# A change to a kernel

A Trainium2 kernel in raw Bass. Each change is traced through the code before it is run; then its result is given, and at the end why.

## The inputs

From the reference program:

~~~python
kernel_name = 'mk_early_fusion_embed_d1_tok_img256_r4_35f27a'
~~~

The reference program's inputs, by name, type and shape:

~~~text
x: float32 [8, 64, 64, 3]
x_txt: int32 [8, 512]
fside_BS_continuous_positions: float32 [8, 512]
L0_tok_fc0_w: float32 [3, 64]
L0_tok_fc0_b: float32 [64]
L0_tok_w1r: float32 [4, 64, 64, 16, 16]
L0_tok_w1i: float32 [4, 64, 64, 16, 16]
L0_tok_w2r: float32 [4, 64, 64, 16, 16]
L0_tok_w2i: float32 [4, 64, 64, 16, 16]
L0_tok_pw_w: float32 [4, 64, 64]
L0_tok_pw_b: float32 [4, 64]
L0_tok_gamma: float32 [4, 64]
L0_tok_beta: float32 [4, 64]
L0_tok_fc1_w: float32 [64, 128]
L0_tok_fc1_b: float32 [128]
L0_tok_fc2_w: float32 [128, 1]
L0_tok_fc2_b: float32 [1]
L0_txt_emb: float32 [64, 64]
L0_txt_locality_shapes: float32 [64, 4]
L0_txt_w1: float32 [128, 64, 7]
L0_txt_b1: float32 [128]
L0_txt_w2: float32 [64, 128, 5]
L0_txt_b2: float32 [64]
L0_txt_w3: float32 [1, 64, 3]
L0_txt_b3: float32 [1]
L0_txt_multiscale_widths: float32 [4]
L0_txt_scale_weights: float32 [4]
L0_attn_A_diag: float32 [64]
L0_attn_G_diag: float32 [64]
L0_attn_dt: float32 [64]
L0_attn_Bmat: float32 [64, 64, 2]
L0_attn_Cmat: float32 [64, 64, 2]
L0_attn_D: float32 [64]
L0_ffn_router_w1: float32 [64, 32]
L0_ffn_router_b1: float32 [32]
L0_ffn_router_w2: float32 [32, 6]
L0_ffn_router_b2: float32 [6]
L0_ffn_expert_w1: float32 [6, 64, 64]
L0_ffn_expert_b1: float32 [6, 64]
L0_ffn_expert_w2: float32 [6, 64, 64]
L0_ffn_expert_b2: float32 [6, 64]
L0_ffn_expert_w3: float32 [6, 64, 64]
L0_ffn_expert_b3: float32 [6, 64]
~~~

## The kernel

This version passes the check below. Parts that the changes do not touch are left out, as marked.

~~~python
from contextlib import ExitStack
import concourse.bass as bass
from concourse import mybir
import numpy as np
F32 = mybir.dt.float32
I32 = mybir.dt.int32
ALU = mybir.AluOpType
ACT = mybir.ActivationFunctionType
AX_X = mybir.AxisListType.X
P = 128
B, BP = 8, 4
X = Y = 64
C = D = 64
LAYERS = 4
KX, KY = 32, 16
PX = X * Y
NPAIR = X // 2
S = 512
ST = S // P
SCALES = 4
L = X + S
TILES = B * L // P
TT = B * ST
T = 32
CH = L // T
# ... lines 26 to 38 stand in the diff
AT, WIDTH = {}, {}
for _tile, _cols in TILES_OF_CONSTANTS.items():
    _n = 0
    for _name, _w in _cols:
        AT[_name] = (_tile, _n, _n + _w)
        _n += _w
# ... lines 45 to 60 stand in the diff
        def sb(name, shape, dt=F32):
            return ctx.enter_context(nc.sbuf_tensor(name, shape, dt))
        def sem(name):
# ... lines 64 to 71 stand in the diff
        tv = sb("tv", [P, 12, TT])
        posb = sb("posb", [P, S])
        xd = sb("xd", [P, S])
        eb = sb("eb", [P, 2, 1024])
        rb = sb("rb", [P, 2, 1024])
        kb = sb("kb", [P, 2 * S])
        basis = sb("basis", [P, S])
        ampr = sb("ampr", [P, 2, D])
        fieldt = sb("fieldt", [D, S])
        cst = sb("cst", [P, WIDTH["main"]])
        lcst = sb("lcst", [P, 131])
# ... lines 83 to 103 stand in the diff
        conv2_act = sem("conv2_act"); ctx_mm = sem("ctx_mm"); emb_mm = sem("emb_mm"); emb_out = sem("emb_out")
        tvec = sem("tvec"); tact = sem("tact")
        tail_in = sem("tail_in"); text_in = sem("text_in")
        pos_in = sem("pos_in"); z_done = sem("z_done"); r_done = sem("r_done"); squared = sem("squared")
        exp_done = sem("exp_done"); sin_done = sem("sin_done"); product = sem("product"); e_free = sem("e_free")
        summed = sem("summed"); field_mm = sem("field_mm"); field_sb = sem("field_sb"); field_tr = sem("field_tr")
# ... lines 110 to 116 stand in the diff
        z_in = [sem(f"z_in{i}") for i in range(4)]
        i1_mm = sem("i1_mm"); ys_ready = sem("ys_ready"); y_in = [sem(f"y_in{i}") for i in range(NY)]
        o_mm = sem("o_mm"); o_stats = sem("o_stats"); o_act = sem("o_act"); bn_dve = sem("bn_dve")
        bn_mm = sem("bn_mm"); bn_act = sem("bn_act")
        fc1_mm = sem("fc1_mm"); fc1_act = sem("fc1_act"); fc2_mm = sem("fc2_mm"); fc0_act = sem("fc0_act"); bn_rs = sem("bn_rs"); ft_ready = sem("ft_ready")
        img_in = sem("img_in")
        ln_dve = sem("ln_dve"); ln_act = sem("ln_act"); tp_mm = sem("tp_mm"); tp_out = sem("tp_out")
        pw_mm = sem("pw_mm"); pw_out = sem("pw_out"); bu_mm = sem("bu_mm"); bu_out = sem("bu_out")
        st_mm = sem("st_mm"); st_out = sem("st_out"); cy_mm = sem("cy_mm"); cy_out = sem("cy_out")
        fx_mm = sem("fx_mm"); fx_out = sem("fx_out"); ao_mm = sem("ao_mm"); ao_out = sem("ao_out")
        tp2_mm = sem("tp2_mm"); tp2_out = sem("tp2_out")
        rh_mm = sem("rh_mm"); rh_act = sem("rh_act"); lg_mm = sem("lg_mm"); gate = sem("gate")
        gate_act = sem("gate_act"); gt_mm = sem("gt_mm"); gt_out = sem("gt_out")
        e1_mm = sem("e1_mm"); e1_act = sem("e1_act"); e2_mm = sem("e2_mm"); e2_act = sem("e2_act")
        gb_mm = sem("gb_mm"); gb_out = sem("gb_out"); e3_mm = sem("e3_mm"); res = sem("res")
        stored = sem("stored")
        toki = ab1[:, 0:1024].bitcast(I32)
        oh = [ab1[:, 1024 + 520 * i:1024 + 520 * (i + 1)] for i in range(2)]
        g1 = [ab1[:, 2064 + 516 * i:2064 + 516 * (i + 1)] for i in range(2)]
# ... lines 136 to 141 stand in the diff
        sx4 = sx.rearrange("p (g c j) -> p g c j", c=CH, j=T)
        mp = hb1[:, 2 * B * L:2 * B * L + (T + 1) * P].rearrange("p (k n) -> p k n", n=P)
        cy = hb1[:, 14336:14336 + 16 * CH].rearrange("p (g c) -> p g c", c=CH)
        mrow = hb1[:, 14700:14828]
        co = hb1[:, 14832:14860]
        un = sp1[:, 0:TILES * D].rearrange("p (t d) -> p t d", d=D)
        w1 = sp1[:, 2304:4608].rearrange("p (t d) -> p t d", d=D)
        h2 = sp1[:, 4608:6912].rearrange("p (t d) -> p t d", d=D)
# ... lines 150 to 156 stand in the diff
        gs = wr1[:, 1728:1728 + 12 * TILES].rearrange("p (k t) -> p k t", t=TILES)
        gates = wr1[:, 2200:2416].rearrange("p (t e) -> p t e", e=E)
        rh = [stage[0:33, 512 * i:512 * (i + 1)] for i in range(2)]
# ... lines 160 to 164 left out
            return v.unsqueeze(2).to_broadcast([P, v.shape[1], n])
        def spectrum_parts(ky):
# ... lines 167 to 174 stand in the diff
                eng.wait_ge(s_act, 8 * l + n // 2)
        block = ctx.enter_context(nc.Block())
        @block.sync
        def _(sp):
            sp.dma_start(csts["text"], ctext).then_inc(text_in, 16)
            for b in range(B):
                if b >= 2:
                    sp.wait_ge(onehot, b - 1)
                sp.dma_start(toki[:, 512 * (b % 2):512 * (b % 2 + 1)], toks[b:b + 1, :].to_broadcast([P, S])
                             ).then_inc(toks_in, 16)
                sp.wait_ge(toks_in, 16 * (b + 1))
                if b == 0:
                    sp.dma_start(cst[:, :], cmain).then_inc(const_in, 16)
            for bp in range(BP):
                if bp >= 2:
                    sp.wait_ge(fc0_mm, 8 * (bp - 1))
                sp.dma_start(xin[bp % 2], xs[bp]).then_inc(x_in, 16)
                sp.wait_ge(x_in, 16 * (bp + 1))
            with sp.Fori(0, LAYERS) as l:
                def weights(n):
                    used = sp.snap(32 * l + n + 1)
                    sp.wait_ge(mix_mm, used)
                    sp.wait_ge(const_in, 16)
                    sp.dma_start(wring[:, n % NW, :], wspec[bass.ds(2 * KY * l + n, 1)].rearrange("l p n -> (l p) n")
# ... lines 199 to 244 stand in the diff
                             w1t[:, ST * b:ST * (b + 1), :]).then_inc(stored, 16)
                sp.dma_start(out[b, 0:X, :], w1t[64 * (b % 2):64 * (b % 2) + 64, TT + b // 2, :]).then_inc(stored, 16)
            sp.wait_ge(stored, 32 * B)
        @block.gpsimd
        def _(pool):
# ... lines 250 to 258 left out
            with pool.Fori(0, LAYERS) as l:
                def unit_sum(m):
                    e, t = eb[:, m % 2, :], m // 2
                    pool.wait_ge(product, 16 * l + m + 1)
                    if m % 2 == 0:
                        pool.wait_ge(field_mm, 8 * l + t + 1)
                        G(basis[:, :], e[:, 0:S], e[:, S:2 * S], ALU.add).then_inc(e_free, 1)
                        nc.gpsimd.tensor_copy(ampr[:, t % 2, :], amps[:, bass.ds(8 * l + t, 1), :].rearrange("p a d -> p (a d)")
                                              ).then_inc(pstep, 1)
                    else:
                        G(e[:, 0:S], e[:, 0:S], e[:, S:2 * S], ALU.add).then_inc(pstep, 1)
                        pool.wait_ge(pstep, 16 * l + 2 * t + 2)
                        G(basis[:, :], basis[:, :], e[:, 0:S], ALU.add).then_inc(summed, 1)
                for m in range(UNITS):
                    pool.wait_ge(z_done, 16 * l + m + 1)
                    G(eb[:, m % 2, :], eb[:, m % 2, :], eb[:, m % 2, :], ALU.mult).then_inc(squared, 1)
                    if m == NW:
                        pool.wait_ge(h_ready, 16 * l + 16)
                        pool.dma_start(lcst[:, :], lconst[bass.ds(l, 1)].rearrange("l p n -> (l p) n")).then_inc(lc_in, 16)
# ... lines 278 to 281 left out
        def _(dve):
# ... lines 283 to 290 left out
            for b in range(B):
# ... lines 292 to 300 left out
                if b >= 1:
                    dve.wait_ge(emb_mm, b)
                    V.tensor_copy(embt[:, ST * (b - 1):ST * b, :],
                                  banks[6][:, 0:ST * 68].rearrange("p (t e) -> p t e", e=68)).then_inc(emb_out, 1)
            dve.wait_ge(emb_mm, B)
            V.tensor_copy(embt[:, ST * (B - 1):ST * B, :],
                          banks[6][:, 0:ST * 68].rearrange("p (t e) -> p t e", e=68)).then_inc(emb_out, 1)
            dve.wait_ge(emb_out, B)
            lp = [embt[:, :, 64 + k] for k in range(4)]
            cen, ph, absw, amp, cxs = tv[:, 0], tv[:, 1], tv[:, 2], tv[:, 3], tv[:, 4]
# ... lines 311 to 327 left out
            def basis_part(l, stage_name, step, chained):
                m, part = AT_STEP.get((stage_name, step), (0, ""))
                t, e, r = m // 2, eb[:, m % 2, :], rb[:, m % 2, :]
                def chain(ins):
                    chained[0] += 1
                    ins.then_inc(dstep, 1)
# ... lines 334 to 351 stand in the diff
                    chain(ins)
                if "r" in part:
                    chain(V.tensor_copy(kb[:, :].bitcast(I32), r))
                    V.tensor_tensor(r, r, kb[:, :].bitcast(I32), ALU.subtract).then_inc(r_done, 1)
                if "p" in part and m:
                    e, r = eb[:, (m - 1) % 2, :], rb[:, (m - 1) % 2, :]
                    dve.wait_ge(exp_done, 16 * l + m)
                    dve.wait_ge(sin_done, 16 * l + m)
                    for k in range(2):
                        s = 2 * ((m - 1) % 2) + k
                        ins = V.scalar_tensor_tensor(out=e[:, S * k:S * (k + 1)], in0=e[:, S * k:S * (k + 1)],
                                                     scalar=sw2[:, s:s + 1], in1=r[:, S * k:S * (k + 1)],
                                                     op0=ALU.mult, op1=ALU.mult)
# ... lines 365 to 387 stand in the diff
                    basis_part(l, "out", q, chained)
                dve.wait_ge(o_stats, 32 * l + 32)
# ... lines 390 to 393 left out
                V.tensor_tensor(bn[:, 2:4], bn[:, 0:2], banks[0][:, 0:2], ALU.add)
                V.tensor_tensor(bn[:, 4:5], m, om, ALU.subtract).then_inc(bn_dve, 1)
# ... lines 396 to 400 left out
                V.tensor_tensor(bn[:, 8:9], bn[:, 5:6], bn[:, 6:7], ALU.add).then_inc(bn_dve, 1)
# ... lines 402 to 404 left out
                V.tensor_tensor(bn[:, 11:12], bn[:, 10:11], lcst[:, 129:130], ALU.mult).then_inc(bn_rs, 1)
                dve.wait_ge(bn_rs, 2 * l + 1)
                V.tensor_tensor(bn[:, 12:13], bn[:, 11:12], bn[:, 7:8], ALU.mult).then_inc(bn_rs, 1)
                dve.wait_ge(bn_rs, 2 * l + 2)
# ... lines 409 to 420 stand in the diff
                link(V.tensor_tensor(dst, src, bc(lnv[:, 1], D), ALU.subtract))
                link(V.tensor_tensor(tmp, dst, dst, ALU.mult))
                link(V.reduce_sum(lnv[:, 2], tmp, AX_X))
                V.tensor_scalar(lnv[:, 3], lnv[:, 2], 1.0 / D, EPS, ALU.mult, ALU.add).then_inc(ln_dve, 1)
# ... lines 425 to 428 left out
            agd = c("agd")
# ... lines 430 to 449 left out
            lo, hi = slice(0, 64), slice(64, 128)
# ... lines 451 to 454 left out
            V.tensor_scalar(mp[:, 1, 0:64], c("eye2"), o(10), None, ALU.mult)
            V.tensor_scalar(mp[:, 1, 64:128], c("eye2"), o(11), None, ALU.mult)
            V.tensor_scalar(mrow[:, 0:64], c("eye2"), o(12), None, ALU.mult)
            V.tensor_scalar(mrow[:, 64:128], c("eye2"), o(13), None, ALU.mult).then_inc(pw_out, 1)
# ... lines 459 to 461 left out
            dve.wait_ge(img_in, 16 * B)
            dve.wait_ge(field_out, B)
            layer_norm(tok[:, :, :], un, w1, 2)
            link(V.tensor_tensor(w1, un, c("dvec").unsqueeze(1).to_broadcast([P, TILES, D]), ALU.mult))
# ... lines 466 to 506 left out
            for rank in range(2):
                top = (p1, p2)[rank]
                eq, sel, nxt = gv[:, 3 * rank], gv[:, 3 * rank + 1], gv[:, 3 * rank + 2]
# ... lines 510 to 526 left out
            V.tensor_tensor(gates, gv[:, 0], gv[:, 3], ALU.add).then_inc(gate, 1)
# ... lines 528 to 530 left out
            for n in range(9):
# ... lines 532 to 541 left out
                V.tensor_tensor(w1t[:, 4 * n:4 * n + 4, :], banks[6 + n % 2][:, 0:256].rearrange("p (t d) -> p t d", d=D),
                                h2[:, 4 * n:4 * n + 4, :], ALU.add).then_inc(res, 1)
        @block.scalar
        def _(act):
            A = nc.scalar.activation
            act.wait_ge(text_in, 16)
            act.wait_ge(pad0, 2)
            for b in range(B):
# ... lines 550 to 553 left out
                A(g1[i][:, 2:2 + S], banks[i][:, :], ACT.Gelu, bias=c("cb1")).then_inc(conv1_act, 1)
# ... lines 555 to 557 left out
                A(g2[i][:, 1:1 + S], banks[2 + i][0:64, :], ACT.Gelu, bias=c("cb2", slice(0, 64))).then_inc(conv2_act, 1)
            act.wait_ge(ctx_mm, B)
            act.wait_ge(emb_out, B)
            A(tv[:, 4], banks[7][:, 0:TT], ACT.Sigmoid, bias=c("cb3")).then_inc(tact, 1)
            A(tv[:, 11], embt[:, :, 66], ACT.Sigmoid).then_inc(tact, 1)
            act.wait_ge(tvec, 1)
            for n in range(32):
                xg, bp = n % 8, n // 8
                act.wait_ge(fc0_mm, n + 1)
                A(hbuf[:, bp, 512 * xg:512 * (xg + 1)], banks[2 + n % 4][:, :], ACT.Identity,
                  bias=c("fc0_b")).then_inc(fc0_act, 1)
            act.wait_ge(fc0_act, 32)
            nc.scalar.copy(bn[:, 14:15], c("fc0_b")).then_inc(h_ready, 16)
# ... lines 571 to 580 stand in the diff
                act.wait_ge(field_mm, 8 * l + 4 * i + 5)
                A(fieldt[:, :], banks[7][0:64, :], ACT.Copy).then_inc(field_sb, 1)
            def field_tokens(l, i):
                act.wait_ge(field_tr, 2 * l + i + 1)
# ... lines 585 to 624 stand in the diff
                field_down(l, 1)
                act.wait_ge(bn_dve, 6 * l + 6)
                act.wait_ge(o_act, 32 * l + 32)
                for g in range(16):
                    px = hbuf[:, :, 256 * g:256 * (g + 1)]
                    A(px, px, ACT.Gelu, scale=bn[:, 11:12], bias=bn[:, 13:14]).then_inc(h_ready, 1)
                    if g == 2:
                        field_tokens(l, 1)
# ... lines 633 to 641 stand in the diff
            act.wait_ge(ln_dve, 1)
            A(lnv[:, 4], lnv[:, 3], ACT.Sqrt).then_inc(ln_act, 1)
            for m in range(18):
                act.wait_ge(bu_mm, m + 1)
                A(sx[:, 512 * m:512 * (m + 1)], banks[4 + m % 2][:, :], ACT.Copy, scale=co[:, 0:1]).then_inc(bu_out, 1)
            act.wait_ge(ln_dve, 3)
            A(lnv[:, 4], lnv[:, 3], ACT.Sqrt).then_inc(ln_act, 1)
            for n in range(9):
# ... lines 650 to 654 left out
                A(rh[n % 2][0:32, :], banks[4 + n % 2][0:32, :], ACT.Relu, bias=c("rb1", slice(0, 32))).then_inc(rh_act, 1)
            act.wait_ge(gate, 1)
            A(pr, lg, ACT.Exp).then_inc(gate_act, 1)
            act.wait_ge(gate, 2)
            A(gs[:, 7], gs[:, 6], ACT.Exp).then_inc(gate_act, 1)
            for n in range(9):
                for k in range(EP):
# ... lines 662 to 665 left out
                    A(hb0[n % 2][:, 512 * k:512 * (k + 1)], banks[m % 2][:, :], ACT.Relu,
                      bias=c("eb1", lo=k, n=1)).then_inc(e1_act, 1)
                for k in range(EP):
# ... lines 669 to 672 left out
                    A(hb2[n % 2][:, 512 * k:512 * (k + 1)], banks[2 + m % 2][:, :], ACT.Relu,
                      bias=c("eb2", lo=k, n=1)).then_inc(e2_act, 1)
        @block.tensor
        def _(pe):
            mm, tr = nc.tensor.matmul, nc.tensor.transpose
# ... lines 678 to 707 left out
            for n in range(32):
                xg, bp = n % 8, n // 8
                if xg == 0:
                    pe.wait_ge(x_in, 16 * (bp + 1))
# ... lines 712 to 721 left out
            def field_transpose(l, i):
                pe.wait_ge(field_sb, 2 * l + i + 1)
                for pt in range(ST):
                    ins = mm(banks[7][:, D * pt:D * (pt + 1)], fieldt[:, P * pt:P * (pt + 1)], c("ident", slice(0, D), n=D),
                             start=True, stop=True)
                ins.then_inc(field_tr, 1)
            def basis_part(l, stage_name, step):
                m, part = AT_STEP.get((stage_name, step), (0, ""))
                if "p" in part and m < UNITS and m % 2 and m >= 3:
                    field(l, (m - 3) // 2)
            with pe.Fori(0, LAYERS) as l:
# ... lines 733 to 757 stand in the diff
                        ins = mm(banks[4 + ky % 2][:, P * bp:P * (bp + 1)], abuf[:, ky, P * bp:P * (bp + 1)],
                                 c("dft_x"), start=True, stop=True)
                    ins.then_inc(f2_mm, 1)
                def inverse_x(ky):
                    pe.wait_ge(z_in[ky % 4], 16 * (4 * l + ky // 4 + 1))
                    if ky >= 2:
# ... lines 764 to 771 stand in the diff
                            pe.wait_ge(zs_ready, 16 * l + ky - 1)
                        for half in range(2):
                            n = 2 * ky + half
                            pe.wait_ge(w_in[n % NW], 16 * (2 * KY // NW * l + n // NW + 1))
                            for k in range(4 * half, 4 * half + 4):
# ... lines 777 to 789 stand in the diff
                for q in range(32):
# ... lines 791 to 803 stand in the diff
                field(l, 2 * ST - 1)
# ... lines 805 to 829 stand in the diff
            pe.wait_ge(ln_dve, 2)
            for g in range(9):
                if g >= 4:
                    pe.wait_ge(tp_out, g - 3)
                for k in range(4):
                    ins = tr(banks[g % 4][0:64, P * k:P * (k + 1)], un[:, 4 * g + k, :], c("ident"))
# ... lines 836 to 844 left out
            mm(banks[0][:, 0:288], mp[:, 1, :], sx4[:, :, :, 0], start=True, stop=True).then_inc(st_mm, 1)
            with pe.Fori(1, T - 1) as j:
                pe.wait_ge(st_out, j)
                mm(banks[0][:, 0:288], mp[:, 1, :], sx4[:, :, :, bass.ds(j, 1)], start=True, stop=True).then_inc(st_mm, 1)
            for ch in range(2, CH):
                pe.wait_ge(cy_out, ch - 1)
                mm(banks[4][:, 0:16], mp[:, T, :], cy[:, :, ch - 1], start=True, stop=True).then_inc(cy_mm, 1)
            pe.wait_ge(cy_out, CH - 1)
            pe.wait_ge(st_out, T - 1)
            for j in range(T):
                if j >= 4:
                    pe.wait_ge(fx_out, j - 3)
                mm(banks[j % 4][:, 0:16 * (CH - 1)], mp[:, j + 1, :], cy[:, :, 1:CH], start=True, stop=True).then_inc(fx_mm, 1)
# ... lines 858 to 932 left out
def spectra():
    th = 2 * np.pi / X
    x = np.arange(X)
    ky = np.arange(KY)
    kx = np.concatenate([np.arange(16), np.arange(48, 64)])
    dft_y = np.zeros((2, Y, 2, 2, KY))
# ... lines 939 to 959 left out
def kernel(**inputs):
# ... lines 961 to 963 left out
    tk = {k[7:]: v for k, v in a.items() if k.startswith("L0_tok_")}
# ... lines 965 to 969 left out
    def put(name, v, row=0, col=0):
        v = v.reshape(v.shape[0], -1)
        tile, lo, _ = AT[name]
        lo += col
        csts[tile][row:row + v.shape[0], lo:lo + v.shape[1]] = v
    dft_y, dft_x, idft_x, idft_y = spectra()
    put("ident", np.eye(P, dtype=f4))
    put("dft_y", dft_y.astype(f4)); put("dft_x", dft_x.astype(f4))
    put("idft_x", np.tile(idft_x, (2, 1)).astype(f4)); put("idft_y", idft_y.astype(f4))
    put("swap", np.roll(np.eye(P, dtype=f4), 64, axis=0))
    for b2 in range(2):
# ... lines 981 to 987 stand in the diff
                put("cw1", tx["w1"][:, :, t].T, r, P * e)
        put("vocab", np.arange(64, dtype=f4)[:, None], r)
        put("agd", np.stack([at["A_diag"], at["G_diag"], at["dt"]], 1), r)
        put("eye2", np.eye(64, dtype=f4), r)
        for k in range(EP):
            e = 2 * k + b2
            put("ew1", ff["expert_w1"][e], 0, P * k + r)
            put("eb1", ff["expert_b1"][e][:, None], r, k)
# ... lines 996 to 1015 left out
    for b2 in range(2):
# ... lines 1017 to 1033 left out
~~~

## The check

Each version is built for the chip and then run in the instruction-level simulator with its race detector on. The run must end, and the outputs must be finite and agree with the reference within bounds. A version can fail by a data race, a semaphore race, a deadlock, NaN or inf, wrong values, a read of memory that it has not written, or a refusal by the build. The simulator fills memory that was never written with NaN and refuses most reads of bytes that still belong to an earlier tile.

## Change 1, to the kernel above

~~~diff
--- before.py
+++ after.py
@@ -26,13 +26,14 @@
 E, EP = 6, 3
 EPS = 1e-5
 TWO_PI_IN = 2 * np.pi * (1 - 2.0 ** -21)
-NW = 4
+NS = 8
+NW = 8
 WC = KX * C // 2
 TILES_OF_CONSTANTS = {
     "main": [("ident", 128), ("dft_y", 64), ("dft_x", 128), ("idft_x", 128), ("idft_y", 256), ("swap", 128)],
     "text": [("cw1", 512), ("cb1", 1), ("cw2", 320), ("cb2", 1), ("cw3", 3), ("cb3", 1), ("emb", 68),
              ("vocab", 1), ("bytepos", ST), ("widths", SCALES), ("swts", SCALES), ("fc0", 128), ("fc0_b", 1)],
-    "tail": [("fc1", 128), ("fc1_b", 1), ("fc2", 15), ("fc2_b", 1), ("agd", 3), ("eye2", 64), ("bmat", 256), ("cmat", 128), ("dvec", 64), ("rw1", 32), ("rb1", 1),
+    "tail": [("fc1", 256), ("fc1_b", 1), ("fc2", 15), ("fc2_b", 1), ("agd", 3), ("eye2", 64), ("bmat", 256), ("cmat", 128), ("dvec", 64), ("rw1", 32), ("rb1", 1),
              ("rw2", 6), ("ew1", 384), ("eb1", 3), ("ew2", 384), ("eb2", 3), ("ew3", 192), ("eb3", 64),
              ("sel", 384)],
 }
@@ -45,16 +46,19 @@
     WIDTH[_tile] = _n
 UNITS = 16
 AT_STEP = {}
-for _u in range(4):
-    for _k, _part in enumerate("zurp"):
-        AT_STEP["forward", 8 * _u + 2 * _k + 1] = (_u, _part)
-for _u in range(5):
-    for _k, _part in enumerate(("z", "ur", "p")):
-        AT_STEP["mix", 3 * _u + _k] = (4 + _u, _part)
-for _u in range(7):
-    for _k, _part in enumerate("zurp"):
-        AT_STEP["out", 4 * _u + _k] = (9 + _u, _part)
-AT_STEP["out", 30] = (UNITS, "p")
+for _k, _part in enumerate("uzrp"):
+    for _u in range(2):
+        AT_STEP["forward", 8 + 4 * _u + _k] = (_u, _part)
+    for _u in range(8):
+        AT_STEP["mix", 4 * _u + _k] = (2 + _u, _part)
+    for _u in range(6):
+        AT_STEP["out", 5 * _u + _k] = (10 + _u, _part)
+AT_STEP["out", 31] = (UNITS, "p")
+STEPS = KY + 3
+FORWARD_X = [(2, 3), (4, 5), (6, 7), (8, 9), (10, 11), (12,), (13,), (14,), (15,)] + [()] * (STEPS - 9)
+INVERSE_X = [()] * 9 + [(0, 1), (2, 3), (4, 5), (6, 7), (8, 9), (10, 11), (12,), (13,), (14,), (15,)]
+READ_Z = [(), (0,), (1,), (2,), (3,)] + [()] * 5 + [(4, 5), (6, 7), (8, 9), (10, 11), (12, 13), (14,), (15,), (), ()]
+GA = 8
 def build_program(nc, xs, toks, pos, cmain, ctext, ctail, lconst, wspec, out):
     nc.disable_value_cache = True
     with ExitStack() as ctx:
@@ -64,8 +68,7 @@
             return ctx.enter_context(nc.semaphore(name))
         hbuf = sb("hbuf", [P, BP, PX])
         abuf = sb("abuf", [P, 16, B * C])
-        spec = sb("spec", [P, KY, 2 * KX, B])
-        wring = sb("wring", [P, NW, WC])
+        big = sb("big", [P, NW * WC + NS * 512])
         stage = sb("stage", [P, 6 * 512])
         tok = sb("tok", [P, TILES, D])
         amps = sb("amps", [P, TT, D])
@@ -83,21 +86,25 @@
         stats = sb("stats", [P, 32, 6])
         bn = sb("bn", [P, 16])
         banks = [ctx.enter_context(nc.psum_tensor(f"bank{i}", [P, 512], F32)) for i in range(8)]
-        zdram = nc.dram_tensor("zdram", (4, 8, 4, 16, 64), F32).ap()
-        xt = [stage[:, 512 * i:512 * (i + 1)] for i in range(2)]
-        af = [stage[:, 512 * (2 + i):512 * (3 + i)] for i in range(4)]
+        zdram = nc.dram_tensor("zdram", (KY, 8, 4, 16, 64), F32).ap()
+        wring = big[:, 0:NW * WC].rearrange("p (n w) -> p n w", w=WC)
+        spec = big[:, NW * WC:NW * WC + NS * 512].rearrange("p (s k b) -> p s k b", s=NS, b=B)
+        af = [stage[:, 512 * i:512 * (i + 1)] for i in range(4)]
         zs = [stage[:, 512 * i:512 * (i + 1)] for i in range(2)]
-        NO = 3
         z2 = [stage[64 * (i % 2):64 * (i % 2) + 64, 512 * (2 + i // 2):512 * (3 + i // 2)] for i in range(4)]
         NY = 2
         ys = [stage[:, 512 * (4 + i):512 * (5 + i)] for i in range(NY)]
+        OB = (4, 5, 6, 0, 1, 2)
+        NO = len(OB)
         ab1 = abuf[:, :, :].rearrange("p a n -> p (a n)")
         hb1 = hbuf[:, :, :].rearrange("p a n -> p (a n)")
-        sp1 = spec[:, :, :, :].rearrange("p a b c -> p (a b c)")
+        sp1 = big[:, :]
         csts = {"main": cst, "text": ab1[:, 4608:4608 + WIDTH["text"]], "tail": ab1[:, 5632:5632 + WIDTH["tail"]]}
         def c(name, rows=slice(0, P), lo=0, n=None):
             tile, a, b = AT[name]
             return csts[tile][rows, a + lo:(b if n is None else a + lo + n)]
+        xt = [big[:, NW * WC + 512 * i:NW * WC + 512 * (i + 1)] for i in range(4)]
+        XB = (0, 1, 4, 5)
         const_in = sem("const_in")
         toks_in = sem("toks_in"); onehot = sem("onehot"); pad0 = sem("pad0")
         conv1_mm = sem("conv1_mm"); conv1_act = sem("conv1_act"); conv2_mm = sem("conv2_mm")
@@ -110,7 +117,7 @@
         field_out = sem("field_out"); vch = sem("vch"); dstep = sem("dstep"); pstep = sem("pstep")
         x_in = sem("x_in"); fc0_mm = sem("fc0_mm"); h_ready = sem("h_ready"); lc_in = sem("lc_in")
         w_in = [sem(f"w_in{i}") for i in range(NW)]
-        t_mm = sem("t_mm"); xt_ready = sem("xt_ready"); f1_mm = sem("f1_mm"); af_ready = sem("af_ready")
+        t_mm = sem("t_mm"); xt_dve = sem("xt_dve"); xt_act = sem("xt_act"); f1_mm = sem("f1_mm"); af_dve = sem("af_dve"); af_act = sem("af_act")
         a_in = [sem(f"a_in{i}") for i in range(4)]
         f2_mm = sem("f2_mm"); s_act = sem("s_act"); s_dve = sem("s_dve"); mix_mm = sem("mix_mm")
         zs_ready = sem("zs_ready"); z_out = [sem(f"z_out{i}") for i in range(4)]
@@ -136,6 +143,9 @@
         g2 = [ab1[0:64, 3096 + 516 * i:3096 + 516 * (i + 1)] for i in range(2)]
         embt = hb1[:, 0:TT * 68].rearrange("p (t e) -> p t e", e=68)
         xin = [sp1[0:6, PX * i:PX * (i + 1)] for i in range(2)]
+        NH = 8
+        hid = [sp1[:, 512 * i:512 * (i + 1)] for i in range(NH)]
+        ft = [stage[:, 512 * i:512 * (i + 1)] for i in range(2)]
         ut = ab1[0:64, 0:B * L]
         utb = ut.rearrange("p (b t) -> p b t", b=B)
         sx = hb1[:, 0:2 * B * L]
@@ -150,7 +160,7 @@
         lnv = sp1[:, 6912:6912 + 8 * TILES].rearrange("p (k t) -> p k t", t=TILES)
         u2t = ab1[0:64, 0:B * L]
         gtt = ab1[64:70, 0:B * L]
-        wr1 = wring[:, :, :].rearrange("p a n -> p (a n)")
+        wr1 = sp1[:, 7200:9616]
         lg = wr1[:, 0:216].rearrange("p (t e) -> p t e", e=E)
         pr = wr1[:, 216:432].rearrange("p (t e) -> p t e", e=E)
         gv = wr1[:, 432:432 + 216 * 6].rearrange("p (k t e) -> p k t e", k=6, e=E)
@@ -167,8 +177,21 @@
             src = banks[4 + ky % 2][:, :].rearrange("p (b k) -> p b k", b=BP)
             for part in range(2):
                 for b2 in range(2):
-                    yield (spec[64 * part:64 * part + 64, ky, :, b2::2].rearrange("p k b -> p b k"),
+                    yield (spec[64 * part:64 * part + 64, ky % NS, :, b2::2].rearrange("p k b -> p b k"),
                            src[64 * b2:64 * b2 + 64, :, 64 * part:64 * part + 64])
+        def spectrum_room(eng, l, ky):
+            eng.wait_ge(f2_mm, 16 * l + ky + 1)
+            if ky >= NS:
+                eng.wait_ge(mix_mm, 32 * l + NW + 2 * (ky - NS + 1))
+        def rows_done(eng, l, g):
+            eng.wait_ge(xt_dve, (GA + 16) * l + (2 * g + 2 if g < GA else GA + g + 1))
+            if g >= GA:
+                eng.wait_ge(xt_act, (16 - GA) * l + g - GA + 1)
+        def y_done(eng, l, g):
+            if g < GA:
+                eng.wait_ge(af_dve, GA * l + g + 1)
+            else:
+                eng.wait_ge(af_act, (16 - GA) * l + g - GA + 1)
         def spectrum_done(eng, l, n):
             eng.wait_ge(s_dve, 8 * l + (n + 1) // 2)
             if n > 1:
@@ -199,46 +222,45 @@
                                  ).then_inc(w_in[n % NW], 16)
                 def positions(i):
                     sp.dma_start(posb[:, :], pos[bass.ds(2 * l + i, 1), :].to_broadcast([P, S])).then_inc(pos_in, 16)
+                for n in range(NW):
+                    weights(n)
                 started = sp.snap(16 * l + 1)
                 halfway = sp.snap(16 * l + UNITS // 2 - 1)
                 sp.wait_ge(h_ready, started)
                 sp.wait_ge(const_in, 16)
                 positions(0)
-                for n in range(NW):
-                    weights(n)
                 for g in range(16):
-                    sp.wait_ge(af_ready, 16 * l + g + 1)
+                    y_done(sp, l, g)
                     sp.dma_start(abuf[g::16, :, :].rearrange("p a n -> p (a n)"), af[g % 4]).then_inc(a_in[g % 4], 16)
                 def z_read(ky):
-                    sp.wait_ge(z_out[ky % 4], 64 * (4 * l + ky // 4 + 1))
-                    sp.dma_start(z2[ky % 4], zdram[ky % 4].rearrange("k q (r b) o -> (k q r) (b o)", r=2)
+                    stored, used = sp.snap(64 * (4 * l + ky // 4 + 1)), sp.snap(16 * l + ky - 3)
+                    sp.wait_ge(z_out[ky % 4], stored)
+                    if ky >= 4:
+                        sp.wait_ge(i1_mm, used)
+                    sp.dma_start(z2[ky % 4], zdram[ky].rearrange("k q (r b) o -> (k q r) (b o)", r=2)
                                  ).then_inc(z_in[ky % 4], 16)
-                for ky in range(KY):
-                    filled = sp.snap(16 * l + ky + 1)
-                    if ky >= 4:
-                        used = sp.snap(16 * l + ky - 3)
-                        sp.wait_ge(i1_mm, used)
-                    sp.wait_ge(zs_ready, filled)
-                    for q in range(4):
-                        sp.dma_start(zdram[ky % 4, :, q].rearrange("k m o -> m k o"),
-                                     zs[ky % 2][32 * q:32 * q + 16, :].rearrange("m (k o) -> m k o", k=8)
-                                     ).then_inc(z_out[ky % 4], 16)
-                    if ky:
-                        z_read(ky - 1)
-                    for n in range(2 * ky + NW, min(2 * ky + NW + 2, 2 * KY)):
+                for step in range(STEPS):
+                    if step < KY:
+                        filled = sp.snap(16 * l + step + 1)
+                        sp.wait_ge(zs_ready, filled)
+                        for q in range(4):
+                            sp.dma_start(zdram[step, :, q].rearrange("k m o -> m k o"),
+                                         zs[step % 2][32 * q:32 * q + 16, :].rearrange("m (k o) -> m k o", k=8)
+                                         ).then_inc(z_out[step % 4], 16)
+                    for ky in READ_Z[step]:
+                        z_read(ky)
+                    for n in range(2 * step + NW, min(2 * step + NW + 2, 2 * KY)):
                         weights(n)
-                    if ky == 7:
+                    if step == 8:
                         sp.wait_ge(z_done, halfway)
                         sp.wait_ge(const_in, 16)
                         positions(1)
-                z_read(KY - 1)
             sp.wait_ge(o_mm, 32 * LAYERS)
             sp.dma_start(csts["tail"], ctail).then_inc(tail_in, 16)
             for b in range(B):
-                sp.wait_ge(ft_ready, b + 1)
+                sp.wait_ge(ft_ready, b // 4 + 1)
                 sp.dma_start(tok[64 * (b % 2):64 * (b % 2) + 64, TT + b // 2, :],
-                             stage[0:8, 512 * (4 + b % 2):512 * (5 + b % 2)]).then_inc(img_in, 16)
-                sp.wait_ge(img_in, 16 * (b + 1))
+                             ft[b // 4][32 * (b % 4):32 * (b % 4) + 8, :]).then_inc(img_in, 16)
             sp.wait_ge(res, 9)
             for b in range(B):
                 sp.dma_start(out[b, X:L, :].rearrange("(t p) d -> p t d", p=P),
@@ -334,18 +356,21 @@
                     dve.wait_ge(dstep, CHAINED * l + chained[0])
                 def of_byte(v):
                     return v[:, bass.ds(8 * l + t, 1)]
-                if "z" in part:
+                if part == "u" and m % 2 == 0:
+                    if m % 8 == 0:
+                        dve.wait_ge(pos_in, 32 * l + 16 * (t // ST) + 16)
+                    chain(V.tensor_scalar(xd[:, :], posb[:, :], of_byte(cen), None, ALU.subtract))
+                if part == "z":
                     if m % 2 == 0:
                         dve.wait_ge(e_free, 8 * l + m // 2 + 1)
-                        if m % 8 == 0:
-                            dve.wait_ge(pos_in, 32 * l + 16 * (t // ST) + 16)
-                        chain(V.tensor_scalar(xd[:, :], posb[:, :], of_byte(cen), None, ALU.subtract))
                     else:
                         dve.wait_ge(summed, 8 * l + m // 2 + 1)
                     for k in range(2):
                         ins = V.tensor_scalar(e[:, S * k:S * (k + 1)], xd[:, :], of_byte(rw[2 * (m % 2) + k]), None, ALU.mult)
                     ins.then_inc(z_done, 1)
                 if "u" in part:
+                    if m >= 2:
+                        dve.wait_ge(product, 16 * l + m - 1)
                     for k in range(2):
                         ins = V.tensor_scalar(r[:, S * k:S * (k + 1)], xd[:, :], of_byte(rw[2 * (m % 2) + k]), of_byte(ph),
                                               ALU.mult, ALU.add)
@@ -365,23 +390,34 @@
                     ins.then_inc(product, 1)
             with dve.Fori(0, LAYERS) as l:
                 chained = [0]
-                for xp in range(NPAIR):
-                    dve.wait_ge(t_mm, 32 * l + xp + 1)
-                    if xp >= 2:
-                        dve.wait_ge(f1_mm, 32 * l + xp - 1)
-                    V.tensor_copy(xt[xp % 2], banks[xp % 2][:, :]).then_inc(xt_ready, 1)
-                    basis_part(l, "forward", xp, chained)
-                for ky in range(0, KY, 2):
-                    dve.wait_ge(f2_mm, 16 * l + ky + 1)
+                for g in range(16):
+                    for xp in (2 * g, 2 * g + 1)[:2 if g < GA else 1]:
+                        dve.wait_ge(t_mm, 32 * l + xp + 1)
+                        if g >= 2:
+                            dve.wait_ge(f1_mm, 16 * l + g - 1)
+                        V.tensor_copy(xt[xp % 4], banks[XB[xp % 4]][:, :]).then_inc(xt_dve, 1)
+                    if 0 < g <= GA:
+                        dve.wait_ge(f1_mm, 16 * l + g)
+                        if g > 4:
+                            dve.wait_ge(a_in[(g - 1) % 4], 16 * (4 * l + (g - 1) // 4))
+                        V.tensor_copy(af[(g - 1) % 4], banks[2 + (g - 1) % 2][:, :]).then_inc(af_dve, 1)
+                    basis_part(l, "forward", g, chained)
+                def spectrum(ky):
+                    spectrum_room(dve, l, ky)
                     for dst, src in spectrum_parts(ky):
                         ins = V.tensor_copy(dst, src)
                     ins.then_inc(s_dve, 1)
+                spectrum(0)
                 for ky in range(KY):
+                    for nxt in FORWARD_X[ky]:
+                        if nxt % 2 == 0:
+                            spectrum(nxt)
+                    basis_part(l, "mix", 2 * ky, chained)
                     dve.wait_ge(mix_mm, 32 * l + NW + 2 * ky + 2)
                     if ky >= 2:
                         dve.wait_ge(z_out[(ky - 2) % 4], 64 * (4 * l + (ky - 2) // 4 + 1))
                     V.tensor_copy(zs[ky % 2], banks[ky % 2][:, :]).then_inc(zs_ready, 1)
-                    basis_part(l, "mix", ky, chained)
+                    basis_part(l, "mix", 2 * ky + 1, chained)
                 for q in range(32):
                     dve.wait_ge(o_act, 32 * l + q + 1)
                     V.bn_stats(stats[:, q, :], hbuf[:, q % BP, 512 * (q // BP):512 * (q // BP + 1)]).then_inc(o_stats, 1)
@@ -409,12 +445,12 @@
                 V.tensor_tensor(bn[:, 13:14], lcst[:, 130:131], bn[:, 12:13], ALU.subtract).then_inc(bn_dve, 1)
                 assert chained[0] == CHAINED
             dve.wait_ge(tail_in, 16)
-            for b in range(B):
-                dve.wait_ge(fc2_mm, 8 * (b + 1))
-                if b >= 2:
-                    dve.wait_ge(img_in, 16 * (b - 1))
-                V.tensor_scalar(stage[0:8, 512 * (4 + b % 2):512 * (5 + b % 2)], banks[4 + b % 2][0:8, :],
-                                c("fc2_b", slice(0, 8)), None, ALU.add).then_inc(ft_ready, 1)
+            for half in range(2):
+                dve.wait_ge(fc2_mm, 8 * (half + 1))
+                for q in range(4):
+                    r = slice(32 * q, 32 * q + 8)
+                    ins = V.tensor_scalar(ft[half][r, :], banks[4 + half][r, :], c("fc2_b", r), None, ALU.add)
+                ins.then_inc(ft_ready, 1)
             def layer_norm(src, dst, tmp, k):
                 link(V.reduce_sum(lnv[:, 0], src, AX_X))
                 link(V.tensor_scalar(lnv[:, 1], lnv[:, 0], 1.0 / D, None, ALU.mult))
@@ -571,10 +607,9 @@
             nc.scalar.copy(bn[:, 15:16], c("fc0_b")).then_inc(mix_mm, NW)
             def basis_part(l, stage_name, step):
                 m, part = AT_STEP.get((stage_name, step), (0, ""))
-                if "r" in part:
+                if "p" in part and m < UNITS:
                     act.wait_ge(squared, 16 * l + m + 1)
                     A(eb[:, m % 2, :], eb[:, m % 2, :], ACT.Exp, scale=-0.5).then_inc(exp_done, 1)
-                if "p" in part and m < UNITS:
                     act.wait_ge(r_done, 16 * l + m + 1)
                     A(rb[:, m % 2, :], rb[:, m % 2, :], ACT.Sin, scale=TWO_PI_IN).then_inc(sin_done, 1)
             def field_down(l, i):
@@ -585,40 +620,48 @@
                 A(tok[:, bass.ds(8 * l + 4 * i, ST), :], banks[7][:, 0:ST * D].rearrange("p (t d) -> p t d", d=D),
                   ACT.Copy).then_inc(field_out, 1)
             with act.Fori(0, LAYERS) as l:
-                for g in range(16):
-                    act.wait_ge(f1_mm, 32 * l + 2 * g + 2)
-                    if g >= 4:
-                        act.wait_ge(a_in[g % 4], 16 * (4 * l + g // 4))
-                    A(af[g % 4], banks[2 + g % 2][:, :], ACT.Copy).then_inc(af_ready, 1)
-                    for xp in (2 * g, 2 * g + 1):
-                        basis_part(l, "forward", xp)
-                for ky in range(1, KY, 2):
-                    act.wait_ge(f2_mm, 16 * l + ky + 1)
+                for g in range(GA, 17):
+                    if g < 16:
+                        act.wait_ge(t_mm, 32 * l + 2 * g + 2)
+                        act.wait_ge(f1_mm, 16 * l + g - 1)
+                        A(xt[(2 * g + 1) % 4], banks[XB[(2 * g + 1) % 4]][:, :], ACT.Copy).then_inc(xt_act, 1)
+                    if g > GA:
+                        act.wait_ge(f1_mm, 16 * l + g)
+                        act.wait_ge(a_in[(g - 1) % 4], 16 * (4 * l + (g - 1) // 4))
+                        A(af[(g - 1) % 4], banks[2 + (g - 1) % 2][:, :], ACT.Copy).then_inc(af_act, 1)
+                        basis_part(l, "forward", g - 1)
+                def spectrum(ky):
+                    spectrum_room(act, l, ky)
                     for dst, src in spectrum_parts(ky):
                         ins = A(dst, src, ACT.Copy)
                     ins.then_inc(s_act, 1)
                 def y_move(ky):
                     act.wait_ge(ys_ready, 16 * l + ky + 1)
                     act.dma_start(abuf[ky::16, :, :].rearrange("p a n -> p (a n)"), ys[ky % NY]).then_inc(y_in[ky % NY], 16)
-                for ky in range(KY):
-                    act.wait_ge(i1_mm, 16 * l + ky + 1)
-                    if ky >= NY:
-                        act.wait_ge(y_in[ky % NY], 16 * (KY // NY * l + ky // NY))
-                    A(ys[ky % NY], banks[2 + ky % 2][:, :], ACT.Copy).then_inc(ys_ready, 1)
-                    if ky:
-                        y_move(ky - 1)
-                    basis_part(l, "mix", ky)
+                spectrum(1)
+                for step in range(STEPS):
+                    for nxt in FORWARD_X[step]:
+                        if nxt % 2 == 1:
+                            spectrum(nxt)
+                    basis_part(l, "mix", 2 * step - 1)
+                    for ky in INVERSE_X[step]:
+                        act.wait_ge(i1_mm, 16 * l + ky + 1)
+                        if ky >= NY:
+                            act.wait_ge(y_in[ky % NY], 16 * (KY // NY * l + ky // NY))
+                        A(ys[ky % NY], banks[2 + ky % 2][:, :], ACT.Copy).then_inc(ys_ready, 1)
+                        if ky:
+                            y_move(ky - 1)
                 y_move(KY - 1)
                 act.wait_ge(lc_in, 16 * (l + 1))
                 for q in range(32):
                     xg, bp = q // BP, q % BP
                     act.wait_ge(o_mm, 32 * l + q + 1)
-                    A(hbuf[:, bp, 512 * xg:512 * (xg + 1)], banks[4 + q % NO][:, :], ACT.Identity,
+                    A(hbuf[:, bp, 512 * xg:512 * (xg + 1)], banks[OB[q % NO]][:, :], ACT.Identity,
                       bias=lcst[:, 128:129]).then_inc(o_act, 1)
                     basis_part(l, "out", q)
-                    if q == 5:
+                    if q == 2:
                         field_down(l, 0)
-                    if q == 9:
+                    if q == 6:
                         field_tokens(l, 0)
                 act.wait_ge(bn_dve, 6 * l + 4)
                 A(bn[:, 9:10], bn[:, 8:9], ACT.Sqrt).then_inc(bn_act, 1)
@@ -633,9 +676,9 @@
             act.wait_ge(tail_in, 16)
             for n in range(64):
                 act.wait_ge(fc1_mm, n + 1)
-                if n >= 4:
-                    act.wait_ge(fc2_mm, n - 3)
-                A(stage[:, 512 * (n % 4):512 * (n % 4 + 1)], banks[n % 4][:, :], ACT.Gelu, bias=c("fc1_b")).then_inc(fc1_act, 1)
+                if n >= NH and n % 4 == 0:
+                    act.wait_ge(fc2_mm, (n - NH) // 4 + 1)
+                A(hid[n % NH], banks[n % 4][:, :], ACT.Gelu, bias=c("fc1_b")).then_inc(fc1_act, 1)
             act.wait_ge(fc1_mm, 64)
             act.wait_ge(tail_in, 16)
             A(co[:, 0:1], c("agd", lo=2, n=1), ACT.Sigmoid).then_inc(ln_act, 1)
@@ -733,25 +776,28 @@
                 def to_rows(xp):
                     if xp % 2 == 0:
                         pe.wait_ge(h_ready, 16 * l + xp // 2 + 1)
-                    if xp >= 2:
-                        pe.wait_ge(xt_ready, 32 * l + xp - 1)
+                    if xp >= 4 and xp % 2 == 0:
+                        rows_done(pe, l, xp // 2 - 2)
                     for bp in range(BP):
-                        ins = tr(banks[xp % 2][:, P * bp:P * (bp + 1)], hbuf[:, bp, P * xp:P * (xp + 1)], c("ident"))
+                        ins = tr(banks[XB[xp % 4]][:, P * bp:P * (bp + 1)], hbuf[:, bp, P * xp:P * (xp + 1)], c("ident"))
                     ins.then_inc(t_mm, 1)
                 to_rows(0)
-                for xp in range(NPAIR):
-                    if xp < NPAIR - 1:
-                        to_rows(xp + 1)
-                    g, half = xp // 2, xp % 2
-                    pe.wait_ge(xt_ready, 32 * l + xp + 1)
-                    if half == 0 and g >= 2:
-                        pe.wait_ge(af_ready, 16 * l + g - 1)
-                    mm(banks[2 + g % 2][64 * half:64 * half + 64, :], c("dft_y"), xt[xp % 2],
-                       start=True, stop=True).then_inc(f1_mm, 1)
-                    basis_part(l, "forward", xp)
+                to_rows(1)
+                for g in range(NPAIR // 2):
+                    if g < NPAIR // 2 - 1:
+                        to_rows(2 * g + 2)
+                        to_rows(2 * g + 3)
+                    rows_done(pe, l, g)
+                    if g >= 2:
+                        y_done(pe, l, g - 2)
+                    for half in range(2):
+                        ins = mm(banks[2 + g % 2][64 * half:64 * half + 64, :], c("dft_y"), xt[(2 * g + half) % 4],
+                                 start=True, stop=True)
+                    ins.then_inc(f1_mm, 1)
+                    basis_part(l, "forward", g)
                 for i in range(4):
                     pe.wait_ge(a_in[i], 64 * (l + 1))
-                for ky in range(KY):
+                def forward_x(ky):
                     if ky >= 2:
                         spectrum_done(pe, l, ky - 1)
                     for bp in range(BP):
@@ -764,8 +810,11 @@
                         pe.wait_ge(ys_ready, 16 * l + ky - 1)
                     mm(banks[2 + ky % 2][:, :], c("idft_x", slice(64 * (ky % 2), 64 * (ky % 2) + 64)), z2[ky % 4],
                        start=True, stop=True).then_inc(i1_mm, 1)
-                LAG = 3
-                for ky in range(KY + LAG):
+                forward_x(0)
+                forward_x(1)
+                for ky in range(STEPS):
+                    for nxt in FORWARD_X[ky]:
+                        forward_x(nxt)
                     if ky < KY:
                         spectrum_done(pe, l, ky + 1)
                         if ky >= 2:
@@ -777,13 +826,13 @@
                                 for q in range(4):
                                     kx = 8 * q + k
                                     ins = mm(banks[ky % 2][32 * q:32 * q + 16, 64 * k:64 * (k + 1)],
-                                             spec[:, ky, 2 * kx:2 * kx + 2, :].rearrange("p r b -> p (r b)"),
+                                             spec[:, ky % NS, 2 * kx:2 * kx + 2, :].rearrange("p r b -> p (r b)"),
                                              wring[:, n % NW, C * (4 * (k % 4) + q):C * (4 * (k % 4) + q + 1)],
                                              start=True, stop=True)
                             ins.then_inc(mix_mm, 1)
-                        basis_part(l, "mix", ky)
-                    if ky >= LAG:
-                        inverse_x(ky - LAG)
+                        basis_part(l, "mix", 2 * ky + 1)
+                    for prev in INVERSE_X[ky]:
+                        inverse_x(prev)
                 pe.wait_ge(lc_in, 16 * (l + 1))
                 for i in range(NY):
                     pe.wait_ge(y_in[i], 16 * KY // NY * (l + 1))
@@ -791,13 +840,13 @@
                     xg, bp = q // BP, q % BP
                     if q >= NO:
                         pe.wait_ge(o_act, 32 * l + q - NO + 1)
-                    mm(banks[4 + q % NO][:, :], lcst[:, 0:P], hbuf[:, bp, 512 * xg:512 * (xg + 1)], start=True, stop=False)
+                    mm(banks[OB[q % NO]][:, :], lcst[:, 0:P], hbuf[:, bp, 512 * xg:512 * (xg + 1)], start=True, stop=False)
                     for h in range(2):
-                        ins = mm(banks[4 + q % NO][:, 256 * h:256 * (h + 1)], abuf[:, 2 * xg + h, P * bp:P * (bp + 1)],
+                        ins = mm(banks[OB[q % NO]][:, 256 * h:256 * (h + 1)], abuf[:, 2 * xg + h, P * bp:P * (bp + 1)],
                                  c("idft_y"), start=False, stop=(h == 1))
                     ins.then_inc(o_mm, 1)
                     basis_part(l, "out", q)
-                    if q == 7:
+                    if q == 4:
                         field_transpose(l, 0)
                 pe.wait_ge(bn_dve, 6 * l + 1)
                 mm(banks[0][:, 0:2], c("swap"), bn[:, 0:2], start=True, stop=True).then_inc(bn_mm, 1)
@@ -805,25 +854,23 @@
                 field_transpose(l, 1)
             pe.wait_ge(tail_in, 16)
             pe.wait_ge(h_ready, 16 * (LAYERS + 1))
-            def head2(n):
-                b, xg = n // 8, n % 8
-                pe.wait_ge(fc1_act, n + 1)
-                if xg == 0 and b >= 2:
-                    pe.wait_ge(ft_ready, b - 1)
-                ins = mm(banks[4 + b % 2][0:8, :], c("fc2", lo=7 - xg, n=8), stage[:, 512 * (n % 4):512 * (n % 4 + 1)],
-                         start=(xg == 0), stop=(xg == 7))
+            def head2(k):
+                half, xg = k // 8, k % 8
+                pe.wait_ge(fc1_act, 4 * k + 4)
+                for q in range(4):
+                    ins = mm(banks[4 + half][32 * q:32 * q + 8, :], c("fc2", lo=7 - xg, n=8), hid[(4 * k + q) % NH],
+                             start=(xg == 0), stop=(xg == 7))
                 ins.then_inc(fc2_mm, 1)
             for n in range(64):
-                b, xg = n // 8, n % 8
+                k, q = n // 4, n % 4
+                b, xg = 4 * (k // 8) + q, k % 8
                 if n >= 4:
                     pe.wait_ge(fc1_act, n - 3)
-                r = slice(64 * (b % 2), 64 * (b % 2) + 64)
-                mm(banks[n % 4][:, :], c("fc1", r), hbuf[r, b // 2, 512 * xg:512 * (xg + 1)],
+                mm(banks[n % 4][:, :], c("fc1", lo=P * (b % 2), n=P), hbuf[:, b // 2, 512 * xg:512 * (xg + 1)],
                    start=True, stop=True).then_inc(fc1_mm, 1)
-                if n >= 2:
-                    head2(n - 2)
-            head2(62)
-            head2(63)
+                if n >= 4 and q == 1:
+                    head2(k - 1)
+            head2(15)
             for k in range(2, T + 1):
                 pe.wait_ge(pw_out, k - 1)
                 mm(banks[7][:, 0:P], mrow[:, :], mp[:, k - 1, :], start=True, stop=True).then_inc(pw_mm, 1)
@@ -981,7 +1028,7 @@
         r = 64 * b2
         put("fc0", tk["fc0_w"], 3 * b2, r)
         put("fc0_b", tk["fc0_b"][:, None], r)
-        put("fc1", tk["fc1_w"], r)
+        put("fc1", tk["fc1_w"], r, P * b2)
         for e in range(4):
             t = 2 * e + b2
             if t < 7:
~~~

### Trace

1. Hunks in order.
 - Constants: `NW` 4→8, `NS = 8`, `fc1` 256 wide.
 - New `AT_STEP`, `FORWARD_X`, `INVERSE_X`, `READ_Z`, `GA`.
 - `big` replaces `spec` and `wring`; `zdram` gets 16 slots; `xt` (4) moves into `big`, `af` to stage 0..2047; `OB` has six banks; `hid`, `ft`, `wr1` are re-placed.
 - Semaphores `xt_dve`, `xt_act`, `af_dve`, `af_act`; helpers for their waits.
 - sync: early weights, delayed `z_read`, batched image DMAs.
 - DVE and ACT: shared row/af copies, interleaved spectra, reordered basis parts.
 - PE: grouped rows, interleaved forward/inverse, six output banks, packed `head2`.
 - Host: `fc1` placed twice.

2. Space. Old `spec` 8192 plus `wring` 4096 is 12288 floats; `big` is 8*1024 + 8*512 = 12288. `wr1` is 2416 wide and `gates` ends at 2416; `lnv` ends at 7200, where `wr1` starts. Tail constants total 2241, and 5632+2241 = 7873 of 8192. All fit.

3. `xin` covers 0..8191, now under the weight slots. Does an early `weights(n)` overwrite it? It waits `mix_mm >= 32l+n+1`; at l=0 the first credit is `.then_inc(mix_mm, NW)`, issued after `act.wait_ge(fc0_act, 32)`, so every fc0 matmul has read. Later, n=8 needs 9, which is 8 plus one mix: slot 0 consumed. PE waits 16*(4l+n//8+1), matching four uses per slot per layer.

4. Row stage. `xt` sits in spectrum slots 0..3. DVE increments `xt_dve` twice for g<8 and once after: 24 a layer; `rows_done` gives 2g+2 up to 16, then 17 at g=8, and ACT adds 8. Slot xp%4 at group g is rewritten after `f1_mm >= 16l+g-1`, so group g-2 was read. PE rewrites XB banks after `rows_done(g-1)` for group g+1. The af banks 2/3 are rewritten after `y_done(g-2)`. First trip g=1: DVE copies af 0 after f1_mm 1; at g=8 it copies af 7; ACT takes 8 at g=9, after f1_mm 9; last, af 15 at g=16. Slot reuse waits `a_in`. DVE takes banks 0/4 and ACT 1/5, so the two do not share a bank.

5. Can spectra overwrite live slots? `spectrum(0)` lands on xt 0, but `f2_mm` comes after PE waited all `a_in`, hence after every f1. ky=8 waits 32l+8+2, both mixes of ky 0; ky=15 waits mixes of ky 7. PE issues forward 8 at step 3 and 15 at step 8, after those mixes. `forward_x(ky)` waits `spectrum_done(ky-1)`, which frees bank 4+ky%2. Those spectra were issued a step earlier by DVE (even) and ACT (odd). No cycle here.

6. Delayed z reads. Could `z_out[0]` for ky=4 at step 10 be met by ky=8's increments? DVE at ky=6 waits `z_out[0]` for ky=4 before writing `zs[0]`; sync issues ky=8 only after zs_ready 9. So ky=4 was complete first. z2 reuse: `z_read(4)` waits i1_mm 1, inverse 0 at PE step 9. `z_read(6)` at step 11 needs inverse 2 from step 10; `z_read(14)` at 15 needs inverse 10 from 14; `z_read(15)` at 16 needs inverse 11 from 14. Inverse 4 at PE step 11 uses sync step 10; inverse 15 at 18 uses sync 16. Both lists have 19 entries.

7. Does `y_move` overwrite `abuf` before forward reads? The first inverse is at step 9, the last forward at step 8; ACT waits `i1_mm`, later in PE order, and the Trainium skill says matmuls complete in program order. Closed.

8. Basis parts. Forward 8..15 hold units 0,1; mix 0..31 units 2..9; out 0..28 units 10..15, with 31 for the last product. DVE runs every mix index; PE and ACT run odd ones, and "p" is at 4u+3, odd. ACT's mix index 2*step-1 reaches 31 at step 16. `r` is rewritten only after `product >= 16l+m-1`, i.e. unit m-2. `xd` moves to "u" with `pos_in` before it. `positions(1)` waits z_done 16l+7, after unit 6's last `posb` read; unit 8 reads at ky 12 after sync step 8. The chained count stays 8+16+16.

9. Deadlock in the basis chain? ACT's unit 7 at step 12 waits DVE's r at ky 11; step 11's evacuations need inverse 4,5, fed by sync step 10. DVE's product 7 is at ky 13, later. In out, unit 13 on ACT at q=18 waits DVE q=17. `if m == NW` now fires at unit 8, z at ky 12, still before the out stage's `lc_in` waits. Every edge points backwards.

10. Bank 7. Field 4 now comes at PE q=8, while ACT reads tokens at q=6. `field` is left out. In the passing code it came at q=11, after o_act 9, while tokens followed ACT's q=9; o_act did not order it there, so the printed sequence relies on a wait inside `field`, which would serve here too. Transposes at q=4 wait `field_sb` from ACT q=2: reachable.

11. `OB` adds banks 0,1,2. The first use, q=3, is after `y_in`, hence after all zs and ys copies. Reuse waits o_act q-5. The swap matmul on bank 0 waits bn_dve, after all stats.

12. Head. `hid[n%8]`: n=8 waits fc2_mm 1, `head2(0)`, issued at n=5 after fc1_act 4. Sixteen increments; DVE waits 8 and 16. Four outputs at partitions 0,32,64,96 lie in separate quadrants, so by the Trainium skill's zero-region rule each `start` clears only its own. `fc1` columns P*b2 hold rows 64*b2, so the full-height product selects the image. `ft` rows go to `tok` in the same 8x512 shape.

13. `fc2_b` is now read at rows 32q..32q+7; its `put` is left out, so whether it fills those rows cannot be seen. `rh` row 32 shares stage 0..1023 with `ft` row 32; its preset is left out too. Printed waits `img_in 16*B` precede the second half of the DVE tail. Neither supports a finding.

14. `hid` lies under `un`; DVE writes that after fc2_mm 16. Later `wr1` users come after the layers.

15. Forecast: no printed line breaks. The riskiest new access is the eight-slot spectrum reuse, closed by `spectrum_room`; the residual doubt is the unseen `fc2_b` rows and the `rh` preset.

Verdict before the run: it passes the check (chance of passing: 76 in 100).

### Result

The version passed the check.

## Why change 1 passed

A near version failed with a data race:

~~~text
RaceCondition: Single-core race (core 0)
WRITE(abuf) without proper synchronization with prior op READ(abuf) which is PE instruction #584, but this WRITE is only synchronized with PE instructions through #583. The current op is SDMA packets on HWDGE queue of Activation (qActDynamicHW) engines 0,1,2,3,4,5,6,7 (#0 on engine 0).
Prior Instruction I-7155 :  PE Matmult wait:S[s_act]>=R[PE_tmp_7152] out=[dt.float32@bank5_set:[[512, 128], [1, 128]]] in=[dt.float32@cst_set+192:[[832, 128], [1, 128]], dt.float32@abuf_set+3584:[[8192, 128], [1, 128]]] start_tensor_calc=True stop_tensor_calc=True tile_size=(128, 128) tile_position=(0, 0) 
[cut]
~~~

From that version to this one (the hunks that bear on the fault; 8 others are left out):

~~~diff
--- before.py
+++ after.py
@@ -55,4 +55,8 @@
         AT_STEP["out", 5 * _u + _k] = (10 + _u, _part)
 AT_STEP["out", 31] = (UNITS, "p")
+STEPS = KY + 3
+FORWARD_X = [(2, 3), (4, 5), (6, 7), (8, 9), (10, 11), (12,), (13,), (14,), (15,)] + [()] * (STEPS - 9)
+INVERSE_X = [()] * 9 + [(0, 1), (2, 3), (4, 5), (6, 7), (8, 9), (10, 11), (12,), (13,), (14,), (15,)]
+READ_Z = [(), (0,), (1,), (2,), (3,)] + [()] * 5 + [(4, 5), (6, 7), (8, 9), (10, 11), (12, 13), (14,), (15,), (), ()]
 GA = 8
 def build_program(nc, xs, toks, pos, cmain, ctext, ctail, lconst, wspec, out):
@@ -635,10 +640,10 @@
                     act.dma_start(abuf[ky::16, :, :].rearrange("p a n -> p (a n)"), ys[ky % NY]).then_inc(y_in[ky % NY], 16)
                 spectrum(1)
-                for step in range(KY + LAG):
-                    if step % 2 == 1 and step + 2 < KY:
-                        spectrum(step + 2)
+                for step in range(STEPS):
+                    for nxt in FORWARD_X[step]:
+                        if nxt % 2 == 1:
+                            spectrum(nxt)
                     basis_part(l, "mix", 2 * step - 1)
-                    if step >= LAG:
-                        ky = step - LAG
+                    for ky in INVERSE_X[step]:
                         act.wait_ge(i1_mm, 16 * l + ky + 1)
                         if ky >= NY:
@@ -822,11 +827,11 @@
                                     kx = 8 * q + k
                                     ins = mm(banks[ky % 2][32 * q:32 * q + 16, 64 * k:64 * (k + 1)],
-                                             spec[:, ky % 4, 2 * kx:2 * kx + 2, :].rearrange("p r b -> p (r b)"),
+                                             spec[:, ky % NS, 2 * kx:2 * kx + 2, :].rearrange("p r b -> p (r b)"),
                                              wring[:, n % NW, C * (4 * (k % 4) + q):C * (4 * (k % 4) + q + 1)],
                                              start=True, stop=True)
                             ins.then_inc(mix_mm, 1)
                         basis_part(l, "mix", 2 * ky + 1)
-                    if ky >= LAG:
-                        inverse_x(ky - LAG)
+                    for prev in INVERSE_X[ky]:
+                        inverse_x(prev)
                 pe.wait_ge(lc_in, 16 * (l + 1))
                 for i in range(NY):
@@ -842,5 +847,5 @@
                     ins.then_inc(o_mm, 1)
                     basis_part(l, "out", q)
-                    if q == 7:
+                    if q == 4:
                         field_transpose(l, 0)
                 pe.wait_ge(bn_dve, 6 * l + 1)
~~~

The riskiest place is `abuf`: each `y_move` writes rows `abuf[ky::16, :, :]`, which stripe all sixteen column blocks that `forward_x` still reads. The DMA runs on Activation's queue, so in this stage it is ordered after PE's `forward_x` reads only by what ACT waited for earlier, such as `act.wait_ge(i1_mm, 16 * l + ky + 1)` and the `f2_mm` waits of `spectrum_room`. These cover every forward before the first move if every `forward_x` stands before the first `inverse_x` in PE order; the Trainium skill states that matmuls complete in program order.

`INVERSE_X = [()] * 9 + [(0, 1), ...` starts inverses at step 9, while `FORWARD_X` issues its last forward, 15, at step 8. `i1_mm` 1 therefore implies that all of the layer's `forward_x` reads of `abuf` are done. ACT's own `spectrum(15)` at step 8, which waits for `f2_mm` 16, gives the same order.

The near version ran `inverse_x(ky - LAG)` on PE and `spectrum(step + 2)` on ACT. Its `LAG` and its forward calls are not printed; with `LAG = 3`, as in the passing kernel, and forward ky + 2 in step ky, inverse 0 comes at step 3 and forward 15 only at step 13. The message shows that fault: an Activation-queue write of `abuf` against PE's read at `abuf_set+3584`, which is ky 7 (3584 / 512) with bp 0, output in bank5. The write is ordered only through #583, the PE instruction just before that read. This fits `y_move(0)`, which ACT issues in step 4 after its wait for inverse 1: inverse 1 ends PE's step 4, and forward 7 opens step 5 if the forwards come first in a step, as they do in this version. A move that had waited for inverse 2 would already be ordered behind forward 7.

Running forwards earlier than inverses needs more spectra in flight, hence `NS = 8` with `spectrum_room`, and later z reads from sixteen `zdram` slots.

On a chip. No chip run of this version is shown, and a pass in the simulator leaves that open.

The trace in hindsight. The forecast was right. Step 7 decided it: last forward at step 8, first inverse at step 9, ACT's `i1_mm` wait and PE order. The trace's last step named the spectrum slots as riskiest, though the near version broke at step 7's place.

Step 4's "DVE takes banks 0/4" holds only from group 8; before that DVE copies all four banks, and ACT none of them. Step 5's "issued a step earlier" is exact only for forwards 4 to 12: forwards 2 and 3 wait for spectra issued before the loop, and 13 to 15 for spectra issued two steps earlier, so its conclusion stands.

Step 10 rested on the left-out `field`, step 13 on left-out lines; the pass settles both for the simulator.

To carry over. When a stage's results are written by DMA in place over a buffer that an earlier stage on PE reads in stripes, and the two stages are interleaved, check that the last reader precedes in PE order the matmul whose semaphore releases the first write.
